# A change to a kernel

A Trainium2 kernel in raw Bass. Each change is traced through the code before it is run; then its result is given, and at the end why.

## The inputs

From the reference program:

~~~python
kernel_name = 'mk_perceiver_d2_seqx_r4_2c201e'
~~~

The reference program's inputs, by name, type and shape:

~~~text
x: float32 [1, 128, 256]
ctx_768: float32 [1, 12544, 192]
L0_xattn_Wq: float32 [256, 512]
L0_xattn_Wk: float32 [192, 512]
L0_xattn_Wv: float32 [192, 512]
L0_xattn_Wo: float32 [512, 256]
L0_xattn_bo: float32 [256]
L0_attn_Wq: float32 [256, 256]
L0_attn_Wk: float32 [256, 256]
L0_attn_Wv: float32 [256, 256]
L0_attn_Wo: float32 [256, 256]
L0_ffn_router_w: float32 [256, 16]
L0_ffn_router_b: float32 [16]
L0_ffn_w_gate: float32 [16, 256, 352]
L0_ffn_w_up: float32 [16, 256, 352]
L0_ffn_w_down: float32 [16, 352, 256]
L0_ffn_sw_gate: float32 [256, 352]
L0_ffn_sw_up: float32 [256, 352]
L0_ffn_sw_down: float32 [352, 256]
L1_xattn_Wq: float32 [256, 256]
L1_xattn_bq: float32 [256]
L1_xattn_Wk: float32 [192, 256]
L1_xattn_bk: float32 [256]
L1_xattn_Wv: float32 [192, 256]
L1_xattn_bv: float32 [256]
L1_xattn_Wo: float32 [256, 256]
L1_xattn_bo: float32 [256]
L1_attn_Wq: float32 [256, 256]
L1_attn_bq: float32 [256]
L1_attn_Wk: float32 [256, 256]
L1_attn_bk: float32 [256]
L1_attn_Wv: float32 [256, 256]
L1_attn_bv: float32 [256]
L1_attn_Wo: float32 [256, 256]
L1_attn_bo: float32 [256]
L1_attn_g1: float32 [256]
L1_attn_be1: float32 [256]
L1_attn_W1: float32 [256, 1024]
L1_attn_b1: float32 [1024]
L1_attn_W2: float32 [1024, 256]
L1_attn_b2: float32 [256]
L1_attn_g2: float32 [256]
L1_attn_be2: float32 [256]
L1_ffn_Wr: float32 [256, 8]
L1_ffn_W1: float32 [8, 256, 1024]
L1_ffn_b1: float32 [8, 1024]
L1_ffn_W2: float32 [8, 1024, 256]
L1_ffn_b2: float32 [8, 256]
~~~

## The kernel

This version passes the check below. Parts that the changes do not touch are left out, as marked.

~~~python
from contextlib import ExitStack
import numpy as np
import concourse.bass as bass
from concourse import mybir
F32 = mybir.dt.float32
F32R = mybir.dt.float32r
U32 = mybir.dt.uint32
BF16 = mybir.dt.bfloat16
ALU = mybir.AluOpType
ACT = mybir.ActivationFunctionType
AX = mybir.AxisListType.X
P = 128
D = 256
DK = 2
C = 192
CB = C - P
S = 12544
TILES = S // P
GT = 2
GROUPS = TILES // GT
GK = GT * P
RAW = 2 * GK
UNITS = 4
HEADS = (8, 16)
HD = (64, 16)
SLOTS = 2
# ... lines 27 to 29 left out
CAP = 20
# ... lines 31 to 33 left out
TOPK = 32
W1 = DK * F1T * P + F1T * D + F1T
QS = P + P + CB + 1
LOWEST = -3.0e38
def xq_offsets(layer):
    inner = HEADS[layer] * HD[layer]
    nb = inner // P
    at, o = {}, 0
    for name, n in ((("wq", DK * inner), ("wk", nb * QS)) if layer == 0 else
                    (("wq", DK * 512), ("wka", D), ("wkb", D), ("bk", D), ("bv", D), ("bq", UNITS))) + (
                    ("wva", inner), ("wvb", inner), ("wo", nb * D), ("bo", D)):
        at[name] = o
        o += n
    return at, o
XQ0, XQ0W = xq_offsets(0)
XQ1, XQ1W = xq_offsets(1)
CONST = {"ident": 0, "before": 128, "causal": 256, "mask2": 384, "mask8": 386, "iota": 394, "rb": 410, "rw": 426,
         "mask4": 458, "pick": 462}
CONSTW = 464
LA = {"wq": 0, "wk": 512, "wv": 1024, "wo": 1536}
LB = {"wq": 0, "wk": 512, "wv": 1024, "wo": 1536, "wr": 2048, "bqk": 2064, "bv": 2576, "bo": 2832,
      "g1": 3088, "be1": 3344, "b2": 3600, "g2": 3856, "be2": 4112, "b1": 4368}
LBW = 4376
FFW = DK * 1024 + F1T * D
def perceiver(nc, x_in, ctx_in, xq0_in, xq1_in, const_in, la_in, lb_in, ff_in, ex0_in, ex1_in, b2_in, k_mem, v_mem, out):
    with ExitStack() as stack:
        def sb(name, shape, dt=F32):
            return stack.enter_context(nc.sbuf_tensor(name, shape, dt))
        names = {}
        def sem(name):
            if name not in names:
                names[name] = stack.enter_context(nc.semaphore(name))
            return names[name]
        ps = stack.enter_context(nc.psum_tensor("ps", [P, 8, 512], F32))
# ... lines 68 to 79 left out
        probs = sb("probs", [P, W1])
        wide = sb("wide", [P, W1])
        run = wide[:, 0:2048]
# ... lines 83 to 99 left out
        ones = sb("ones", [P, CB])
        x = sb("x", [P, D])
        xn = sb("xn", [P, D])
        xt = sb("xt", [P, D])
        ya = sb("ya", [P, D])
        yb = sb("yb", [P, D])
        qt = sb("qt", [P, 512])
# ... lines 107 to 112 left out
        ident = cst[:, 0:128]
# ... lines 114 to 122 left out
        def tile_buffer(layer, slot, j):
            return 2 * slot + j if layer == 0 else j
        def front_bank(layer, q):
            return q if layer == 0 else 4 * q
        def back_bank(layer, q):
            return 4 + q if layer == 0 else 2
        def unit_halves(tile, odd, rows=slice(0, CB)):
            return tile[rows, :].rearrange("p (b w k) -> p w b k", w=2, k=GK)[:, odd]
        def chain(eng, name):
            count = [0]
            def link(ins):
                count[0] += 1
                ins.then_inc(sem(name), 1)
                eng.wait_ge(sem(name), count[0])
            return link
        def ctx_count(phase, slot, g):
            per_phase = (GROUPS + 1) // 2 if slot == 0 else GROUPS // 2
            return 16 * (phase * per_phase + 1) + 8 * (g - slot)
        def kv_count(slot, g):
            return 16 + 8 * (g - slot)
        def groups(eng, body):
            body(0, 0, True)
            body(1, 1, True)
            with eng.Fori(1, GROUPS // 2) as i:
                body(2 * i, 0, False)
                body(2 * i + 1, 1, False)
            body(GROUPS - 1, 0, False)
# ... lines 150 to 156 left out
            def load(layer, g, slot, first):
                if not first:
                    sp.wait_ge(sem(f"hi{layer}"), g - 1)
                sp.dma_start(raw[slot][:], ctx_in[g]).then_inc(sem(f"ctx{slot}"), 16)
            def load_all(g, slot, first):
                if not first:
                    sp.wait_ge(sem("split0"), g - 1)
                sp.dma_start(raw[slot][:], ctx_in[g]).then_inc(sem(f"ctx{slot}"), 16)
            def store_kv(g, slot):
                sp.wait_ge(sem("staged"), 2 * g + 2)
                at = slot * 1024
                sp.dma_start(v_mem[g], stage[:, at:at + 512]).then_inc(sem(f"kv_out{slot}"), 16)
                sp.dma_start(k_mem[g], stage[:, at + 512:at + 1024]).then_inc(sem(f"kv_out{slot}"), 16)
            def load_kv(g, slot, first):
                at = slot * 1024
                if not first:
                    sp.wait_ge(sem("kk"), g - 1)
                sp.dma_start(kv_sb[:, at + 512:at + 1024], k_mem[g]).then_inc(sem(f"k_in{slot}"), 16)
                if not first:
                    sp.wait_ge(sem("v_sb1"), (g - 1) * GT)
                sp.dma_start(kv_sb[:, at:at + 512], v_mem[g]).then_inc(sem(f"v_in{slot}"), 16)
            def max_row(layer):
                sp.wait_ge(sem("max_t"), layer + 1)
                sp.dma_start(scr[CB:CB + 1, 0:HEADS[layer] * P], m_t[0:HEADS[layer], :]).then_inc(sem("max_row"), 16)
# ... lines 181 to 215 left out
        def _(pool):
            def load0(e, slot):
                pool.dma_start(ring[:, slot * W0:(slot + 1) * W0], ex0_in[e]).then_inc(sem(f"ring{slot}"), 16)
            one = ones[:, 0:1].to_broadcast([P, GK])
            def round_hi(g, slot, first):
                pool.wait_ge(sem(f"ctx{slot}"), ctx_count(0, slot, g))
                if not first:
                    pool.wait_ge(sem("s1b_0"), (g - 1) * GT * UNITS1[0])
                pool.tensor_tensor(t_e[slot][0:CB, :], raw[slot][0:CB, GK:2 * GK], one[0:CB], ALU.mult)
                pool.tensor_tensor(t_ha[slot][:], raw[slot][:, 0:GK], one, ALU.mult).then_inc(sem("hi0"), 1)
            def split_all(g, slot, first):
                pool.wait_ge(sem(f"ctx{slot}"), ctx_count(2, slot, g))
                if not first:
                    pool.wait_ge(sem("v1"), g - 1)
                r = raw[slot]
                pool.tensor_tensor(t_e[slot][0:CB, :], r[0:CB, GK:2 * GK], one[0:CB], ALU.mult)
                pool.tensor_tensor(t_ha[slot][:], r[:, 0:GK], one, ALU.mult)
                pool.tensor_tensor(t_b[slot][:], r[:, GK:2 * GK], one, ALU.mult).then_inc(sem("part1"), 1)
                pool.wait_ge(sem("part1"), 2 * g + 1)
                pool.tensor_tensor(t_la[slot][:], r[:, 0:GK], t_ha[slot][:].bitcast(F32), ALU.subtract)\
                    .then_inc(sem("part1"), 1)
                pool.wait_ge(sem("part1"), 2 * g + 2)
                pool.tensor_tensor(t_b[slot][CB:P, :], r[CB:P, GK:2 * GK], t_b[slot][CB:P, :].bitcast(F32),
                                   ALU.subtract).then_inc(sem("hi1"), 1)
                pool.wait_ge(sem("hi1"), g + 1)
            pool.wait_ge(sem("ones"), 1)
            groups(pool, round_hi)
            pool.wait_ge(sem("shift"), 1)
            pool.dma_start(wlb[:, 0:2048], la_in).then_inc(sem("la_loaded"), 16)
            pool.dma_start(wx1[:], xq1_in).then_inc(sem("xq1_loaded"), 16)
            pool.dma_start(b2[:], b2_in).then_inc(sem("b2_loaded"), 16)
            for e in range(4):
                load0(e, e)
            pool.wait_ge(sem("x_done"), 1)
            pool.dma_start(wa[:, 0:FFW], ff_in).then_inc(sem("ff_loaded"), 16)
            pool.wait_ge(sem("x_done"), 2)
            pool.dma_start(wlb[:], lb_in).then_inc(sem("lb_loaded"), 16)
            with pool.Fori(0, 3) as i:
                for k in range(4):
                    pool.wait_ge(sem("down0"), 4 * i + k + 1)
                    load0(4 * i + k + 4, k)
            pool.wait_ge(sem("down0"), 13)
            load0(16, 0)
            pool.wait_ge(sem("split0"), GROUPS)
            pool.wait_ge(sem("pv0"), 2 * TILES)
            groups(pool, split_all)
            pool.wait_ge(sem("lanes"), 2)
            for s in range(SLOTS):
                pool.memset(ke[s][CB:CB + 1, :].bitcast(F32), 1.0).then_inc(sem("ke_ones"), 1)
            pool.wait_ge(sem("down0"), E0 + 1)
            pool.wait_ge(sem("shift"), 2)
            pool.dma_start(ring[:, 0:W1], ex1_in[0]).then_inc(sem("big0"), 16)
            pool.dma_start(ring[:, W1:2 * W1], ex1_in[1]).then_inc(sem("big1"), 16)
            pool.wait_ge(sem("x_done"), 4)
            pool.dma_start(probs[:], ex1_in[2]).then_inc(sem("big2"), 16)
            pool.dma_start(wide[:], ex1_in[3]).then_inc(sem("big3"), 16)
            big = (ring[:, 0:W1], ring[:, W1:2 * W1], probs[:], wide[:])
            for e in range(4, E1):
                pool.wait_ge(sem("down1"), e - 3)
                pool.dma_start(big[e % 4], ex1_in[e]).then_inc(sem(f"big{e % 4}"), 16)
        @block.scalar
        def _(act):
            def root(n):
                act.wait_ge(sem("var"), n + 1)
                act.activation(stat[:, n, 9:10], stat[:, n, 8:9], ACT.Sqrt).then_inc(sem("std"), 1)
            def keep_half(layer, t, q, first):
                units, depth = UNITS1[layer], DEPTH1[layer]
                if not first:
                    act.wait_ge(sem(f"run{layer}"), t - depth + 1)
                for u in range(units):
                    act.wait_ge(sem(f"s1b_{layer}"), t * units + u + 1)
                    c = (q * units + u) * 512
                    act.copy(half16[:, c:c + 512], ps[:, back_bank(layer, q) + u, :]).then_inc(sem(f"half{layer}"), 1)
# ... lines 289 to 304 left out
            def keep_keys(g, slot, first):
                act.wait_ge(sem("k1"), g + 1)
                if not first:
                    act.wait_ge(sem("s1b_1"), (g - 1) * GT * UNITS1[1])
                act.copy(ke[slot][:, 0:512], ps[:, 6, :]).then_inc(sem("keys1"), 1)
                if not first:
                    act.wait_ge(sem(f"kv_out{slot}"), 2 * kv_count(slot, g - 2))
                act.copy(stage[:, slot * 1024 + 512:(slot + 1) * 1024], ps[:, 6, :]).then_inc(sem("staged"), 1)
            def keep_values(g, slot):
                act.wait_ge(sem("v1"), g + 1)
                act.copy(stage[:, slot * 1024:slot * 1024 + 512], ps[:, 7, :]).then_inc(sem("staged"), 1)
            def pass1(layer):
                def body(g, slot, first, last=False):
                    if layer == 1 and not last:
                        keep_keys(g + 1, 1 - slot, first and slot == 0)
                    for j in range(GT):
                        q = tile_buffer(layer, slot, j)
                        keep_half(layer, g * GT + j, q, first and (slot == 0 or layer == 0))
                        if layer == 1 and j == 0 and not last:
                            keep_values(g + 1, 1 - slot)
# ... lines 325 to 333 left out
            def pass2(layer):
                def body(g, slot, first):
                    for j in range(GT):
                        exps(layer, g * GT + j, j, first and slot == 0)
                groups(act, body)
            def cross(layer):
                root(3 * layer)
                pass1(layer)
                if layer == 1:
                    act.copy(q_ha[:], q_all).then_inc(sem("q_hi"), 1)
                pass2(layer)
# ... lines 345 to 356 left out
            def silu(e, par):
                act.wait_ge(sem("up0"), e + 1)
                if not (isinstance(e, int) and e < 2):
                    act.wait_ge(sem("hid0"), e - 1)
                act.activation(probs[:, par * 1024:par * 1024 + 384], ps[:, par, 0:384], ACT.Silu)\
                   .then_inc(sem("silu"), 1)
            for e in range(5):
# ... lines 364 to 383 left out
            act.activation(sm[:, 16:24], sm[:, 0:8], ACT.Exp).then_inc(sem("prob_r"), 1)
            big = (ring[:, 0:W1], ring[:, W1:2 * W1], probs[:], wide[:])
            for e in range(E1):
                act.wait_ge(sem("up1"), e + 1)
                if e >= 2:
                    act.wait_ge(sem("down1"), e - 1)
                for m in range(F1T):
                    last = act.activation(wa[:, (e % 2) * 1024 + m * P:(e % 2) * 1024 + (m + 1) * P],
                                          ps[:, 2 * (e % 2) + m // 4, (m % 4) * P:(m % 4 + 1) * P], ACT.Gelu,
                                          bias=big[e % 4][:, W1 - F1T + m:W1 - F1T + m + 1])
                last.then_inc(sem("gelu1"), 1)
        @block.tensor
        def _(pe):
            def turn_x(n, k, src):
                pe.wait_ge(sem("xn"), n + 1)
                pe.transpose(ps[:, 7, 0:128], src[:, 0:128], ident)
                pe.transpose(ps[:, 7, 128:256], src[:, 128:256], ident).then_inc(sem("xt_psum"), 1)
                pe.wait_ge(sem("xt"), k + 1)
            def mm(o, l, r, k, n, **more):
                return pe.matmul(o, l, r, start=(k == 0), stop=(k == n - 1), **more)
            def fold():
                pe.wait_ge(sem("wq0_loaded"), 16)
                inner = HEADS[0] * HD[0]
                for b in range(4):
                    for k in range(DK):
                        c = XQ0["wq"] + k * inner + b * P
                        last = mm(ps[:, 0, b * P:(b + 1) * P], wa[:, c:c + P], xt[:, k * P:(k + 1) * P], k, DK)
                last.then_inc(sem("q_psum"), 1)
                pe.wait_ge(sem("q_diag"), 1)
                pe.wait_ge(sem("xq0_loaded"), 16)
                for c in range(2):
                    for part, (o, m) in enumerate(((0, P), (P, P), (2 * P, CB + 1))):
                        for b in range(2 * c, 2 * c + 2):
                            last = mm(ps[0:m, 1 + 3 * c + part, (b % 2) * 256:(b % 2) * 256 + 256],
                                      wa[:, XQ0["wk"] + b * QS + o:XQ0["wk"] + b * QS + o + m],
                                      scr[:, b * 256:(b + 1) * 256], 0, 1)
                    last.then_inc(sem("q_folded"), 1)
                pe.wait_ge(sem("q_chunk"), 2)
            def queries1():
                pe.wait_ge(sem("xq1_loaded"), 16)
                for u in range(UNITS):
                    for k in range(DK):
                        c = XQ1["wq"] + k * 512 + u * P
                        last = mm(ps[:, 0, u * P:(u + 1) * P], wx1[:, c:c + P], xt[:, k * P:(k + 1) * P], k, DK)
                last.then_inc(sem("q_psum"), 1)
            def keys1(g, slot, first):
# ... lines 430 to 433 left out
                for b in range(2):
                    o = ps[:, 6, b * GK:(b + 1) * GK]
                    ws = slice(b * P, (b + 1) * P)
                    mm(o, wk_ha[:, ws], t_ha[slot][:], 0, 5)
                    mm(o, wk_la[:, ws], t_ha[slot][:], 1, 5)
# ... lines 439 to 442 left out
            def values1(g, slot, first):
                if not first:
                    pe.wait_ge(sem("staged"), 2 * g)
                for j in range(GT):
                    ks = slice(j * P, (j + 1) * P)
                    o = ps[:, 7, j * D:(j + 1) * D]
                    mm(o, t_ha[slot][:, ks], wv_ha[:, 0:D], 0, 5)
                    mm(o, t_ha[slot][:, ks], wv_la[:, 0:D], 1, 5)
                    mm(o, t_la[slot][:, ks], wv_ha[:, 0:D], 2, 5)
                    mm(o, t_b[slot][:, ks], wv_hb[:, 0:D], 3, 5)
                    last = mm(o, t_b[slot][0:CB, ks], wv_lb[:, 0:D], 4, 5)
                last.then_inc(sem("v1"), 1)
            def cross(layer):
                heads = HEADS[layer]
                units2 = heads // 4
                turn_x(3 * layer, 3 * layer, xn)
                if layer == 0:
                    fold()
                else:
                    queries1()
                def scores1(g, slot, first, after=False):
                    if layer == 0:
                        pe.wait_ge(sem("hi0"), g + 1)
                    else:
                        if not after:
                            keys1(g + 1, 1 - slot, False)
                        pe.wait_ge(sem("keys1"), g + 1)
                    units, depth = UNITS1[layer], DEPTH1[layer]
                    for j in range(GT):
                        t = g * GT + j
                        q = tile_buffer(layer, slot, j)
                        ks = slice(j * P, (j + 1) * P)
                        fresh = first and t < depth
                        for n in range(2 * units):
                            cs = slice(n * 512, (n + 1) * 512)
                            if n >= units:
                                u = n - units
# ... lines 480 to 499 left out
                if layer == 1:
                    keys1(0, 0, True)
                    values1(0, 0, True)
                    pe.wait_ge(sem("q_diag"), 2)
                scores1(0, 0, True)
                scores1(1, 1, True)
                with pe.Fori(1, GROUPS // 2) as i:
                    scores1(2 * i, 0, False)
                    scores1(2 * i + 1, 1, False)
                scores1(GROUPS - 1, 0, False, True)
                def turn_lanes(heads, bank):
                    for n, h in enumerate(heads):
                        last = pe.transpose(ps[:, bank + n // 4, (n % 4) * P:(n % 4 + 1) * P],
                                            run[:, h * P:(h + 1) * P], ident)
                    return last
                pe.wait_ge(sem(f"front{layer}"), TILES)
                turn_lanes(range(heads // 2), (2, 6)[layer]).then_inc(sem("lanes_f"), 1)
                pe.wait_ge(sem("lanes"), layer + 1)
                turn_lanes(range(heads // 2, heads), (3, 0)[layer]).then_inc(sem("lanes_t"), 1)
                pe.wait_ge(sem("max_q"), layer + 1)
                pe.transpose(ps[0:heads, 4, 0:P], sm[:, 0:heads], ident).then_inc(sem("max_psum"), 1)
                def values(t, j, slot, skip):
                    if not skip:
                        pe.wait_ge(sem("v_sb0"), t - 1)
                    ks = slice(j * P, (j + 1) * P)
                    o = ps[:, v_bank[j], :]
                    mm(o, t_ha[slot][:, ks], wv_ha[:], 0, 5)
                    mm(o, t_ha[slot][:, ks], wv_la[:], 1, 5)
                    mm(o, t_la[slot][:, ks], wv_ha[:], 2, 5)
                    mm(o, t_b[slot][:, ks], wv_hb[:], 3, 5)
                    mm(o, t_b[slot][0:CB, ks], wv_lb[:], 4, 5).then_inc(sem("v_psum0"), 1)
                def scores2(t, j, slot, u, skip):
                    n = t * units2 + u
                    if not skip:
                        pe.wait_ge(sem(f"exp{layer}"), n + 1 - units2)
                    ks = slice(j * P, (j + 1) * P)
                    cs = slice(u * 512, (u + 1) * 512)
                    o = ps[:, s_bank[layer][u], :]
                    if layer == 0:
# ... lines 539 to 545 left out
                    else:
                        us = slice(u * GK + j * P, u * GK + (j + 1) * P)
                        mm(o, kk[slot][:, us], q_ha[:, cs], 0, 2)
                        if skip and u == 0:
# ... lines 550 to 553 left out
                def products(t, j, slot, u, start, stop):
# ... lines 555 to 557 left out
                    for k in range(4):
                        h = 4 * u + k
                        e = probs[:, j * 2048 + h * P:j * 2048 + (h + 1) * P]
                        if layer == 0:
                            last = pe.matmul(ps[64 * (k % 2):64 * (k % 2) + 64, 4, (h // 2) * P:(h // 2 + 1) * P],
                                             v_sb[j][:, h * 64:(h + 1) * 64], e,
                                             start=(start and h < 2), stop=stop, skip_group_check=True)
                        else:
                            last = pe.matmul(ps[32 * k:32 * k + 32, 4, u * P:(u + 1) * P], v_sb[j][:, h * 32:(h + 1) * 32],
                                             e, start=(start and u == 0), stop=stop, skip_group_check=True)
                    last.then_inc(sem(f"pv{layer}"), 1)
                def step(g, slot, j, first=False, last=False):
                    t = g * GT + j
                    ns, nj = (slot, 1) if j == 0 else (1 - slot, 0)
                    if j == 1 and not last:
                        pe.wait_ge(sem("split0" if layer == 0 else "kk"), g + 2)
                    if layer == 0 and not last:
                        values(t + 1, nj, ns, first and slot == 0 and j == 0)
                    for u in range(units2):
                        if not last:
                            scores2(t + 1, nj, ns, u, False)
                    for u in range(units2):
                        products(t, j, slot, u, first and slot == 0 and j == 0, last)
                def pair(g, slot, first):
                    step(g, slot, 0, first)
                    step(g, slot, 1, first)
                pe.wait_ge(sem("split0" if layer == 0 else "kk"), 1)
                if layer == 0:
                    values(0, 0, 0, True)
                for u in range(units2):
                    scores2(0, 0, 0, u, True)
                pair(0, 0, True)
                pair(1, 1, True)
                with pe.Fori(1, GROUPS // 2) as i:
                    pair(2 * i, 0, False)
                    pair(2 * i + 1, 1, False)
                step(GROUPS - 1, 0, 0)
                step(GROUPS - 1, 0, 1, last=True)
            pe.wait_ge(sem("const_loaded"), 16)
            cross(0)
            pe.wait_ge(sem("lsum"), TILES)
            for h in range(8):
                last = pe.matmul(ps[64 * (h % 2):64 * (h % 2) + 64, 5, (h // 2) * P:(h // 2 + 1) * P], ones[:],
                                 run[:, h * P:(h + 1) * P], start=(h < 2), stop=True, skip_group_check=True)
            last.then_inc(sem("den_psum"), 1)
            pe.wait_ge(sem("ot"), 1)
            for b in range(4):
                last = mm(ps[:, 6, 0:D], qt[:, b * P:(b + 1) * P], wa[:, XQ0["wo"] + b * D:XQ0["wo"] + (b + 1) * D], b, 4)
            last.then_inc(sem("y"), 1)
            turn_x(1, 1, xn)
            pe.wait_ge(sem("la_loaded"), 16)
            for i, name in enumerate(("wq", "wk")):
                for b in range(2):
                    for k in range(DK):
                        c = LA[name] + k * D + b * P
                        mm(ps[:, 0, i * D + b * P:i * D + (b + 1) * P], wlb[:, c:c + P], xt[:, k * P:(k + 1) * P], k, DK)
            for k in range(DK):
                last = mm(ps[:, 1, 0:D], xt[:, k * P:(k + 1) * P], wlb[:, LA["wv"] + k * D:LA["wv"] + (k + 1) * D], k, DK)
            last.then_inc(sem("qkv_psum"), 1)
            pe.wait_ge(sem("k_diag"), 1)
            for c in range(4):
                mm(ps[:, 2 + c, :], qt[:, (c // 2) * P:(c // 2 + 1) * P], probs[:, c * 512:(c + 1) * 512], 0, 1)\
                    .then_inc(sem("s_a"), 1)
            for c in range(4):
                pe.wait_ge(sem("prob_a"), c + 1)
                for h in range(4 * c, 4 * c + 4):
                    last = pe.transpose(ps[:, 2 + c, (h % 4) * P:(h % 4 + 1) * P], run[:, h * P:(h + 1) * P], ident)
                last.then_inc(sem("pt_psum"), 1)
            for c in range(4):
                pe.wait_ge(sem("pt"), c + 1)
                for h in range(4 * c, 4 * c + 4):
                    last = mm(ps[:, 6, h * 16:(h + 1) * 16], scr[:, h * P:(h + 1) * P], ya[:, h * 16:(h + 1) * 16], 0, 1)
            last.then_inc(sem("o_a"), 1)
            def project(n, src, w, at):
                pe.wait_ge(sem("head_out"), n + 1)
                pe.transpose(ps[:, 7, 0:128], src[:, 0:128], ident)
                pe.transpose(ps[:, 7, 128:256], src[:, 128:256], ident).then_inc(sem("head_t_psum"), 1)
                pe.wait_ge(sem("head_t"), n + 1)
                for k in range(DK):
                    last = mm(ps[:, 5, 0:D], xt[:, k * P:(k + 1) * P], w[:, at + k * D:at + (k + 1) * D], k, DK)
                last.then_inc(sem("y"), 1)
            project(0, yb, wlb, LA["wo"])
            turn_x(2, 2, xn)
            for k in range(DK):
                last = mm(ps[:, 6, 0:E0], xt[:, k * P:(k + 1) * P], cst[:, CONST["rw"] + k * E0:CONST["rw"] + (k + 1) * E0], k, DK)
            last.then_inc(sem("router"), 1)
            def up0(e, slot, par):
                first = isinstance(e, int)
                pe.wait_ge(sem(f"ring{slot}"), 16 * (e // 4 + 1) if first else 4 * (e - slot) + 16)
                if not (first and e < 2):
                    pe.wait_ge(sem("hid0"), e - 1)
                w = ring[:, slot * W0:(slot + 1) * W0]
                for i in range(2):
                    for m in range(F0T):
                        for k in range(DK):
                            c = (i * DK + k) * F0T * P + m * P
                            last = mm(ps[:, 2 * i + par, m * P:(m + 1) * P], w[:, c:c + P], xt[:, k * P:(k + 1) * P], k, DK)
                last.then_inc(sem("up0"), 1)
            def down0(e, slot, par):
                pe.wait_ge(sem("hid0"), e + 1)
                if not (isinstance(e, int) and e < 2):
                    pe.wait_ge(sem("acc0"), e - 1)
                w = ring[:, slot * W0 + 4 * F0T * P:(slot + 1) * W0]
                for m in range(F0T):
                    last = mm(ps[:, 4 + par, 0:D], probs[:, 2048 + par * 1024 + m * P:2048 + par * 1024 + (m + 1) * P],
                              w[:, m * D:(m + 1) * D], m, F0T)
                last.then_inc(sem("down0"), 1)
            up0(0, 0, 0)
            pe.wait_ge(sem("chosen"), 1)
            pe.matmul(ps[:, 6, 32:32 + E0], cst[:, CONST["before"]:CONST["before"] + P], sm[:, 64:64 + E0],
                      start=True, stop=True).then_inc(sem("rank"), 1)
            for e in range(1, 5):
                up0(e, e % 4, e % 2)
# ... lines 671 to 677 left out
            pe.wait_ge(sem("o_sb"), 1)
            for u in range(4):
                last = pe.transpose(ps[:, 5, u * P:(u + 1) * P], qt[:, u * P:(u + 1) * P], ident)
            last.then_inc(sem("o_t"), 1)
            project(1, yb, wx1, XQ1["wo"])
            turn_x(4, 4, xn)
            pe.wait_ge(sem("lb_loaded"), 16)
            for i, name in enumerate(("wq", "wk", "wv")):
                for k in range(DK):
                    last = mm(ps[:, i // 2, (i % 2) * D:(i % 2) * D + D], xt[:, k * P:(k + 1) * P],
                              wlb[:, LB[name] + k * D:LB[name] + (k + 1) * D], k, DK)
            last.then_inc(sem("qkv_psum"), 1)
            pe.wait_ge(sem("unit_qk"), 1)
            for b in range(2):
                mm(ps[:, 2, b * P:(b + 1) * P], qt[:, D + b * P:D + (b + 1) * P], ya[:, b * P:(b + 1) * P], 0, 1)
            for b in range(2):
                last = pe.transpose(ps[:, 3, b * P:(b + 1) * P], qt[:, b * P:(b + 1) * P], ident)
            last.then_inc(sem("kv_psum"), 1)
            pe.wait_ge(sem("kv"), 1)
            for b in range(2):
                last = mm(ps[:, 4, b * P:(b + 1) * P], raw[0][:, b * P:(b + 1) * P], raw[0][:, D + b * P:D + (b + 1) * P], 0, 1)
            last.then_inc(sem("lin_psum"), 1)
            pe.wait_ge(sem("lin"), 1)
            for b in range(2):
                last = mm(ps[:, 5, 0:D], yb[:, b * P:(b + 1) * P], wlb[:, LB["wo"] + b * D:LB["wo"] + (b + 1) * D], b, 2)
            last.then_inc(sem("y"), 1)
            turn_x(5, 5, ya)
            pe.wait_ge(sem("ff_loaded"), 16)
            for m in range(F1T):
                for k in range(DK):
                    last = mm(ps[:, m // 4, (m % 4) * P:(m % 4 + 1) * P], wa[:, k * 1024 + m * P:k * 1024 + (m + 1) * P],
                              xt[:, k * P:(k + 1) * P], k, DK)
            last.then_inc(sem("ff_up"), 1)
            pe.wait_ge(sem("ff_hid"), 1)
            for m in range(F1T):
                last = mm(ps[:, 5, 0:D], raw[m // 4][:, (m % 4) * P:(m % 4 + 1) * P],
                          wa[:, 2048 + m * D:2048 + (m + 1) * D], m, F1T)
            last.then_inc(sem("y"), 1)
            turn_x(7, 6, xn)
            for k in range(DK):
                last = mm(ps[:, 6, 0:E1], xt[:, k * P:(k + 1) * P], wlb[:, LB["wr"] + k * E1:LB["wr"] + (k + 1) * E1], k, DK)
            last.then_inc(sem("router"), 1)
            big = (ring[:, 0:W1], ring[:, W1:2 * W1], probs[:], wide[:])
            def up1(e):
                pe.wait_ge(sem(f"big{e % 4}"), 16 * (e // 4 + 1))
                if e >= 2:
                    pe.wait_ge(sem("gelu1"), e - 1)
                for m in range(F1T):
                    for k in range(DK):
                        c = k * F1T * P + m * P
                        last = mm(ps[:, 2 * (e % 2) + m // 4, (m % 4) * P:(m % 4 + 1) * P], big[e % 4][:, c:c + P],
                                  xt[:, k * P:(k + 1) * P], k, DK)
                last.then_inc(sem("up1"), 1)
            def down1(e):
                pe.wait_ge(sem("gelu1"), e + 1)
                if e >= 2:
                    pe.wait_ge(sem("acc1"), e - 1)
                for m in range(F1T):
                    c = DK * F1T * P + m * D
                    last = mm(ps[:, 4 + e % 2, 0:D], wa[:, (e % 2) * 1024 + m * P:(e % 2) * 1024 + (m + 1) * P],
                              big[e % 4][:, c:c + D], m, F1T)
                last.then_inc(sem("down1"), 1)
            up1(0)
            pe.wait_ge(sem("scores_r"), 1)
            pe.transpose(ps[0:E1, 6, 128:256], sm[:, 32:32 + E1], ident).then_inc(sem("scores_t"), 1)
            up1(1)
            pe.wait_ge(sem("picked"), 1)
            pe.transpose(ps[:, 6, 256:256 + E1], sel[:, 3 * P:4 * P], ident[0:E1, 0:E1])
            pe.wait_ge(sem("b2_loaded"), 16)
            mm(ps[:, 7, 0:D], sel[:, 3 * P:4 * P], b2[:], 0, 1).then_inc(sem("weights_psum"), 1)
# ... lines 748 to 752 left out
        def _(dve):
            link = chain(dve, "dve_step")
            dve.wait_ge(sem("x_loaded"), 16)
            def norm(n, src, dst, eps, scale=None, shift=None):
                link(dve.bn_stats(stat[:, n, 0:6], src[:]))
                link(dve.bn_aggr(stat[:, n, 6:8], stat[:, n, 0:6]))
                dve.tensor_scalar(stat[:, n, 8:9], stat[:, n, 7:8], eps, None, ALU.add).then_inc(sem("var"), 1)
                dve.wait_ge(sem("std"), n + 1)
                link(dve.reciprocal(stat[:, n, 10:11], stat[:, n, 9:10]))
                last = dve.tensor_scalar(dst[:], src[:], stat[:, n, 6:7], stat[:, n, 10:11], ALU.subtract, ALU.mult)
                if scale is not None:
                    link(last)
                    link(dve.tensor_tensor(dst[:], dst[:], scale, ALU.mult))
                    last = dve.tensor_tensor(dst[:], dst[:], shift, ALU.add)
                last.then_inc(sem("xn"), 1)
                dve.wait_ge(sem("xn"), n + 1)
            def take_xt(k):
                dve.wait_ge(sem("xt_psum"), k + 1)
                dve.tensor_copy(xt[:], ps[:, 7, 0:D]).then_inc(sem("xt"), 1)
            def spread(ap, n):
                return ap.unsqueeze(2).to_broadcast([P, ap.shape[1], n])
            def fold():
                for s in range(SLOTS):
                    link(dve.memset(t_e[s][CB:CB + 2, :].bitcast(F32), 1.0))
                dve.memset(ones[:], 1.0).then_inc(sem("ones"), 1)
                clear_maxima(0)
                dve.wait_ge(sem("const_loaded"), 16)
                dve.wait_ge(sem("q_psum"), 1)
                link(dve.tensor_scalar(qt[:], ps[:, 0, :], float(HD[0]) ** -0.5, None, ALU.mult))
                for b in range(4):
                    last = dve.tensor_tensor(
                        scr[:, b * 2 * P:(b + 1) * 2 * P].rearrange("p (h q) -> p h q", h=2),
                        qt[:, b * P:(b + 1) * P].unsqueeze(1).to_broadcast([P, 2, P]),
                        spread(cst[:, CONST["mask2"]:CONST["mask2"] + 2], P), ALU.mult)
                last.then_inc(sem("q_diag"), 1)
                for c in range(2):
                    dve.wait_ge(sem("q_folded"), c + 1)
                    b = 1 + 3 * c
                    cs = slice(c * 512, (c + 1) * 512)
                    dve.tensor_copy(q_ha[:, cs], ps[:, b, :])
                    dve.tensor_copy(q_b[:, cs], ps[:, b + 1, :])
                    link(dve.tensor_copy(q_he[0:CB + 1, cs], ps[0:CB + 1, b + 2, :]))
                    dve.tensor_tensor(q_la[:, cs], ps[:, b, :], q_ha[:, cs].bitcast(F32), ALU.subtract)
                    dve.tensor_tensor(q_le[0:CB, cs], ps[0:CB, b + 2, :], q_he[0:CB, cs].bitcast(F32), ALU.subtract)\
                       .then_inc(sem("q_chunk"), 1)
# ... lines 798 to 812 left out
            def clear1():
                for q in (q_la, q_b):
                    dve.memset(q[CB:P, 0:512].bitcast(F32), 0.0)
                    dve.memset(q[0:CB, 512:1024].bitcast(F32), 0.0)
                for i in range(2):
                    link(dve.memset(v_sb[i][:], 0.0))
                    link(dve.memset(v_sb[i][:].rearrange("p (h w) -> p h w", w=32)[:, :, 16:17], 1.0))
                clear_maxima(1)
            def clear_maxima(layer):
                half = HEADS[layer] * 64
                dve.memset(run[:, 0:half], LOWEST)
                link(dve.memset(half16[:, 2048:2048 + half], LOWEST))
            def value_his(n, va, vb):
                link(dve.tensor_copy(wv_ha[:, 0:n], va))
                link(dve.tensor_copy(wv_hb[:, 0:n], vb))
            def value_los(n, va, vb):
                link(dve.tensor_tensor(wv_la[:, 0:n], va, wv_ha[:, 0:n].bitcast(F32), ALU.subtract))
                link(dve.tensor_tensor(wv_lb[:, 0:n], vb[0:CB, :], wv_hb[0:CB, 0:n].bitcast(F32), ALU.subtract))
# ... lines 831 to 845 left out
            def cross(layer):
# ... lines 847 to 856 left out
                def maxima(g, slot, first):
                    for j in range(GT):
# ... lines 859 to 868 left out
                        if not (first and slot == 0 and j == 0):
                            dve.wait_ge(sem(f"run{layer}"), t)
                        dve.tensor_tensor(run16, half16[:, q * half:(q + 1) * half], run16, ALU.max)\
                           .then_inc(sem(f"run{layer}"), 1)
                groups(dve, maxima)
                dve.wait_ge(sem(f"run{layer}"), TILES)
                dve.tensor_copy(run[:, half:2 * half], run16).then_inc(sem("lanes"), 1)
                if layer == 0:
                    va, vb = wa[:, XQ0["wva"]:XQ0["wva"] + 512], wa[:, XQ0["wvb"]:XQ0["wvb"] + 512]
# ... lines 878 to 906 left out
                def keep_values(g, slot, j, first):
                    if j == 0:
                        dve.wait_ge(sem(f"v_in{slot}"), kv_count(slot, g))
                    t = g * GT + j
                    if not first:
                        dve.wait_ge(sem("pv1"), (t - 1) * units2)
                    v = kv_sb[:, slot * 1024 + j * D:slot * 1024 + (j + 1) * D]
                    dve.tensor_copy(v_sb[j][:].rearrange("p (h w) -> p h w", w=32)[:, :, 0:16],
                                    v.rearrange("p (h d) -> p h d", h=16)).then_inc(sem("v_sb1"), 1)
# ... lines 916 to 931 left out
                def sum_lanes(t, j, first):
                    dve.wait_ge(sem("exp0"), (t + 1) * units2)
                    e = probs[:, j * 2048:j * 2048 + 1024]
                    if first:
                        dve.tensor_copy(run[:, 0:1024], e).then_inc(sem("lsum"), 1)
                    else:
                        dve.wait_ge(sem("lsum"), t)
                        dve.tensor_tensor(run[:, 0:1024], run[:, 0:1024], e, ALU.add).then_inc(sem("lsum"), 1)
                def tile(g, slot, j, first):
                    if layer == 0:
                        sum_lanes(g * GT + j, j, first and j == 0)
                    else:
                        keep_values(g, slot, j, first)
                def body(g, slot, first, last=False):
                    start = first and slot == 0
                    tile(g, slot, 0, start)
                    if not last:
                        (split if layer == 0 else keep_keys)(g + 1, 1 - slot, start)
                    tile(g, slot, 1, start)
                (split if layer == 0 else keep_keys)(0, 0, True)
                dve.wait_ge(sem("max_row"), 16 * (layer + 1))
                if layer == 0:
                    dve.tensor_tensor(q_le[CB:CB + 1, 0:1024], q_he[CB:CB + 1, :].bitcast(F32),
                                      scr[CB:CB + 1, 0:1024], ALU.subtract).then_inc(sem("shift"), 1)
                else:
                    dve.tensor_scalar(q_le[CB:CB + 1, :], scr[CB:CB + 1, :], -1.0, None, ALU.mult).then_inc(sem("shift"), 1)
                body(0, 0, True)
                body(1, 1, True)
                with dve.Fori(1, GROUPS // 2) as i:
                    body(2 * i, 0, False)
                    body(2 * i + 1, 1, False)
                body(GROUPS - 1, 0, False, True)
                dve.wait_ge(sem(f"pv{layer}"), TILES * units2)
            def add_y(n, bank, bias):
                dve.wait_ge(sem("y"), n + 1)
                link(dve.tensor_tensor(ya[:], ps[:, bank, 0:D], bias, ALU.add))
                dve.tensor_tensor(x[:], x[:], ya[:], ALU.add).then_inc(sem("x_done"), 1)
            def head_t(n):
                dve.wait_ge(sem("head_t_psum"), n + 1)
                dve.tensor_copy(xt[:], ps[:, 7, 0:D]).then_inc(sem("head_t"), 1)
            cross(0)
            dve.wait_ge(sem("den_psum"), 1)
            link(dve.reciprocal(probs[:, 0:512], ps[:, 5, :]))
            dve.tensor_tensor(qt[:], ps[:, 4, :], probs[:, 0:512], ALU.mult).then_inc(sem("ot"), 1)
            add_y(0, 6, wa[:, XQ0["bo"]:XQ0["bo"] + D])
            dve.wait_ge(sem("x_done"), 1)
            norm(1, x, xn, 1e-5)
            take_xt(1)
            dve.wait_ge(sem("qkv_psum"), 1)
            link(dve.tensor_scalar(qt[:, 0:D], ps[:, 0, 0:D], 0.25, None, ALU.mult))
            link(dve.tensor_copy(qt[:, D:2 * D], ps[:, 0, D:2 * D]))
            link(dve.tensor_copy(ya[:], ps[:, 1, 0:D]))
            for b in range(2):
                last = dve.tensor_tensor(probs[:, b * 1024:(b + 1) * 1024].rearrange("p (h q) -> p h q", h=8),
                                         qt[:, D + b * P:D + (b + 1) * P].unsqueeze(1).to_broadcast([P, 8, P]),
                                         spread(cst[:, CONST["mask8"]:CONST["mask8"] + 8], P), ALU.mult)
            last.then_inc(sem("k_diag"), 1)
# ... lines 989 to 991 left out
            value_los(D, wx1[:, XQ1["wva"]:XQ1["wva"] + D], wx1[:, XQ1["wvb"]:XQ1["wvb"] + D])
            run3 = run.rearrange("p (h n) -> p h n", h=16)
            causal = cst[:, CONST["causal"]:CONST["causal"] + P].unsqueeze(1).to_broadcast([P, 4, P])
            for c in range(4):
# ... lines 996 to 1001 left out
            link(dve.tensor_reduce(sm[:, 16:32], run3, AX, ALU.add))
            link(dve.reciprocal(sm[:, 32:48], sm[:, 16:32]))
            dve.wait_ge(sem("o_a"), 1)
            dve.tensor_tensor(yb[:].rearrange("p (h d) -> p h d", h=16), ps[:, 6, 0:D].rearrange("p (h d) -> p h d", h=16),
# ... lines 1006 to 1044 left out
            def hidden0(e, par):
                dve.wait_ge(sem("silu"), e + 1)
                if not (isinstance(e, int) and e < 2):
                    dve.wait_ge(sem("down0"), e - 1)
                dve.tensor_tensor(probs[:, 2048 + par * 1024:2048 + par * 1024 + 384], ps[:, 2 + par, 0:384],
                                  probs[:, par * 1024:par * 1024 + 384], ALU.mult).then_inc(sem("hid0"), 1)
            def sum0(e, par):
                dve.wait_ge(sem("down0"), e + 1)
                if isinstance(e, int) and e == 0:
                    dve.tensor_tensor(ya[:], ps[:, 4, 0:D], xn[:], ALU.add).then_inc(sem("acc0"), 1)
                    return
                dve.wait_ge(sem("acc0"), e)
                w = sm[:, 175 + e:176 + e] if isinstance(e, int) else sm[:, bass.ds(e + 175, 1)]
                dve.scalar_tensor_tensor(ya[:], ps[:, 4 + par, 0:D], w, ya[:], ALU.mult, ALU.add)\
                   .then_inc(sem("acc0"), 1)
# ... lines 1060 to 1069 left out
            dve.wait_ge(sem("acc0"), E0 + 1)
            dve.tensor_tensor(x[:], x[:], ya[:], ALU.add).then_inc(sem("x_done"), 1)
            dve.wait_ge(sem("x_done"), 3)
            cross(1)
            dve.tensor_copy(qt[:], ps[:, 4, :]).then_inc(sem("o_sb"), 1)
            dve.wait_ge(sem("o_t"), 1)
            heads = ps[:, 5, :].rearrange("p (h w) -> p h w", w=32)
# ... lines 1077 to 1083 left out
            def lb(name, n=D):
                return wlb[:, LB[name]:LB[name] + n]
# ... lines 1086 to 1089 left out
            link(dve.tensor_tensor(ya[:], ps[:, 1, 0:D], lb("bv"), ALU.add))
            dve.tensor_scalar(raw[1][:, 0:512], qt[:], 0.0, None, ALU.min).then_inc(sem("elu_in"), 1)
            dve.wait_ge(sem("elu_exp"), 1)
            link(dve.tensor_scalar(raw[0][:, 0:512], raw[1][:, 0:512], -1.0, None, ALU.add))
# ... lines 1094 to 1118 left out
            norm(6, yb, ya, 1e-12, lb("g2"), lb("be2"))
            dve.tensor_tensor(x[:], x[:], ya[:], ALU.add).then_inc(sem("x_done"), 1)
            dve.wait_ge(sem("x_done"), 5)
            norm(7, x, xn, 1e-5)
# ... lines 1123 to 1142 left out
            dve.wait_ge(sem("acc1"), E1)
            dve.tensor_copy(ya[:], x[:]).then_inc(sem("result"), 1)
def tiles(w, n=P):
    k = w.shape[0] // n
    return w.reshape(k, n, w.shape[1]).transpose(1, 0, 2).reshape(n, -1)
def rows(v):
    return np.broadcast_to(np.asarray(v).reshape(1, -1), (P, np.asarray(v).size))
def twice(w):
    u = w.reshape(w.shape[0], UNITS, 1, CB)
    return np.broadcast_to(u, (w.shape[0], UNITS, 2, CB)).reshape(w.shape[0], -1)
def xq0_pack(wq, wk, wv, wo, bo):
    nb = wq.shape[1] // P
    kt = wk.T.reshape(nb, P, C)
    kt = np.concatenate([kt[:, :, 0:P], kt[:, :, P:], kt[:, :, P:], kt[:, :, P:], np.zeros((nb, P, 1), wk.dtype)], 2)
    return np.concatenate([tiles(wq), kt.transpose(1, 0, 2).reshape(P, -1), wv[0:P], np.concatenate([wv[P:], wv[P:]], 0),
                           tiles(wo), rows(bo)], 1)
def xq1_pack(wq, wk, wv, wo, bo, bq, bk, bv):
    return np.concatenate([tiles(twice(wq)), wk[0:P], np.concatenate([wk[P:], wk[P:]], 0), rows(bk),
                           rows(bv), twice(bq.reshape(1, -1)).reshape(UNITS, P).T, wv[0:P],
                           np.concatenate([wv[P:], wv[P:]], 0), tiles(wo), rows(bo)], 1)
def constants():
    p = np.arange(P)
    f = np.float32
    return (np.eye(P, dtype=f), (p[:, None] < p[None, :]).astype(f),
            np.where(p[None, :] > p[:, None], f(-1e30), f(0)).astype(f),
            (p[:, None] // 64 == np.arange(2)[None, :]).astype(f),
            (p[:, None] // 16 == np.arange(8)[None, :]).astype(f),
            np.broadcast_to(np.arange(E0, dtype=f)[None, :], (P, E0))), (
            (p[:, None] % 64 // 16 == np.arange(4)[None, :]).astype(f),
            (p[:, None] == CB + np.arange(2)[None, :]).astype(f))
def kernel(**inputs):
# ... lines 1174 to 1180 left out
    first, last = constants()
    def wide_f(w):
        return np.concatenate([w, np.zeros((*w.shape[:-1], F0T * P - F0), w.dtype)], -1)
    def expert0(g, u, d):
        dp = np.concatenate([d, np.zeros((F0T * P - F0, D), d.dtype)], 0)
        return np.concatenate([tiles(wide_f(g)), tiles(wide_f(u)), tiles(dp)], 1)
# ... lines 1187 to 1209 left out
    for name, v in arrays.items():
        v = np.ascontiguousarray(v)
        given[name] = v
        aps.append(nc.dram_tensor(name, v.shape, mybir.dt.from_np(v.dtype), kind="ExternalInput").ap())
    out = nc.dram_tensor("out", (P, D), F32, kind="ExternalOutput").ap()
    k_mem = nc.dram_tensor("k_mem", (GROUPS, P, 2 * GK), F32).ap()
    v_mem = nc.dram_tensor("v_mem", (GROUPS, P, 2 * GK), F32).ap()
# ... lines 1217 to 1220 left out
~~~

## The check

Each version is built for the chip and then run in the instruction-level simulator with its race detector on. The run must end, and the outputs must be finite and agree with the reference within bounds. A version can fail by a data race, a semaphore race, a deadlock, NaN or inf, wrong values, a read of memory that it has not written, or a refusal by the build. The simulator fills memory that was never written with NaN and refuses most reads of bytes that still belong to an earlier tile. The race detector takes semaphore waits and drains, with what follows from them, as order. Queue order serves between TensorE's matmuls and transposes, except in the row-tile case below; on another engine it does not order a compute instruction's write after an earlier compute instruction's read, whatever the distance. It also counts as data races, when nothing orders them, two engines on one PSUM bank and 32-partition quadrant, reads included; two matmuls from different row tiles of one tiling mode into one bank and quadrant; and two Pool instructions in which different Q7 cores both read or both write the same 16 partitions, the cores being counted from each operand's start partition. A wait on an engine's compute instruction covers its earlier compute instructions. Most reads of SBUF or PSUM bytes last written under another tensor's name are refused, padding included.

## Change 1, to the kernel above

~~~diff
--- before.py
+++ after.py
@@ -394,10 +394,15 @@
                 last.then_inc(sem("gelu1"), 1)
         @block.tensor
         def _(pe):
-            def turn_x(n, k, src):
+            def keep_warm(n):
+                for _ in range(n):
+                    pe.matmul(ps[:, 7, 384:512], ident, ident, start=True, stop=True)
+            def turn_x(n, k, src, fill=10):
+                keep_warm(fill)
                 pe.wait_ge(sem("xn"), n + 1)
                 pe.transpose(ps[:, 7, 0:128], src[:, 0:128], ident)
                 pe.transpose(ps[:, 7, 128:256], src[:, 128:256], ident).then_inc(sem("xt_psum"), 1)
+                keep_warm(2)
                 pe.wait_ge(sem("xt"), k + 1)
             def mm(o, l, r, k, n, **more):
                 return pe.matmul(o, l, r, start=(k == 0), stop=(k == n - 1), **more)
@@ -455,7 +460,7 @@
             def cross(layer):
                 heads = HEADS[layer]
                 units2 = heads // 4
-                turn_x(3 * layer, 3 * layer, xn)
+                turn_x(3 * layer, 3 * layer, xn, fill=(0, 11)[layer])
                 if layer == 0:
                     fold()
                 else:
@@ -516,6 +521,7 @@
                 turn_lanes(range(heads // 2), (2, 6)[layer]).then_inc(sem("lanes_f"), 1)
                 pe.wait_ge(sem("lanes"), layer + 1)
                 turn_lanes(range(heads // 2, heads), (3, 0)[layer]).then_inc(sem("lanes_t"), 1)
+                keep_warm((4, 8)[layer])
                 pe.wait_ge(sem("max_q"), layer + 1)
                 pe.transpose(ps[0:heads, 4, 0:P], sm[:, 0:heads], ident).then_inc(sem("max_psum"), 1)
                 def values(t, j, slot, skip):
@@ -581,6 +587,7 @@
                 def pair(g, slot, first):
                     step(g, slot, 0, first)
                     step(g, slot, 1, first)
+                keep_warm((4, 12)[layer])
                 pe.wait_ge(sem("split0" if layer == 0 else "kk"), 1)
                 if layer == 0:
                     values(0, 0, 0, True)
@@ -599,9 +606,11 @@
             for h in range(8):
                 last = pe.matmul(ps[64 * (h % 2):64 * (h % 2) + 64, 5, (h // 2) * P:(h // 2 + 1) * P], ones[:],
                                  run[:, h * P:(h + 1) * P], start=(h < 2), stop=True, skip_group_check=True)
-            last.then_inc(sem("den_psum"), 1)
-            pe.wait_ge(sem("ot"), 1)
+                if h % 2 == 1:
+                    last.then_inc(sem("den_psum"), 1)
+            keep_warm(4)
             for b in range(4):
+                pe.wait_ge(sem("ot"), b + 1)
                 last = mm(ps[:, 6, 0:D], qt[:, b * P:(b + 1) * P], wa[:, XQ0["wo"] + b * D:XQ0["wo"] + (b + 1) * D], b, 4)
             last.then_inc(sem("y"), 1)
             turn_x(1, 1, xn)
@@ -614,10 +623,12 @@
             for k in range(DK):
                 last = mm(ps[:, 1, 0:D], xt[:, k * P:(k + 1) * P], wlb[:, LA["wv"] + k * D:LA["wv"] + (k + 1) * D], k, DK)
             last.then_inc(sem("qkv_psum"), 1)
+            keep_warm(14)
             pe.wait_ge(sem("k_diag"), 1)
             for c in range(4):
                 mm(ps[:, 2 + c, :], qt[:, (c // 2) * P:(c // 2 + 1) * P], probs[:, c * 512:(c + 1) * 512], 0, 1)\
                     .then_inc(sem("s_a"), 1)
+            keep_warm(5)
             for c in range(4):
                 pe.wait_ge(sem("prob_a"), c + 1)
                 for h in range(4 * c, 4 * c + 4):
@@ -629,9 +640,11 @@
                     last = mm(ps[:, 6, h * 16:(h + 1) * 16], scr[:, h * P:(h + 1) * P], ya[:, h * 16:(h + 1) * 16], 0, 1)
             last.then_inc(sem("o_a"), 1)
             def project(n, src, w, at):
+                keep_warm(4)
                 pe.wait_ge(sem("head_out"), n + 1)
                 pe.transpose(ps[:, 7, 0:128], src[:, 0:128], ident)
                 pe.transpose(ps[:, 7, 128:256], src[:, 128:256], ident).then_inc(sem("head_t_psum"), 1)
+                keep_warm(2)
                 pe.wait_ge(sem("head_t"), n + 1)
                 for k in range(DK):
                     last = mm(ps[:, 5, 0:D], xt[:, k * P:(k + 1) * P], w[:, at + k * D:at + (k + 1) * D], k, DK)
@@ -687,33 +700,37 @@
                     last = mm(ps[:, i // 2, (i % 2) * D:(i % 2) * D + D], xt[:, k * P:(k + 1) * P],
                               wlb[:, LB[name] + k * D:LB[name] + (k + 1) * D], k, DK)
             last.then_inc(sem("qkv_psum"), 1)
+            keep_warm(26)
             pe.wait_ge(sem("unit_qk"), 1)
             for b in range(2):
                 mm(ps[:, 2, b * P:(b + 1) * P], qt[:, D + b * P:D + (b + 1) * P], ya[:, b * P:(b + 1) * P], 0, 1)
             for b in range(2):
                 last = pe.transpose(ps[:, 3, b * P:(b + 1) * P], qt[:, b * P:(b + 1) * P], ident)
             last.then_inc(sem("kv_psum"), 1)
+            keep_warm(4)
             pe.wait_ge(sem("kv"), 1)
             for b in range(2):
                 last = mm(ps[:, 4, b * P:(b + 1) * P], raw[0][:, b * P:(b + 1) * P], raw[0][:, D + b * P:D + (b + 1) * P], 0, 1)
             last.then_inc(sem("lin_psum"), 1)
+            keep_warm(2)
             pe.wait_ge(sem("lin"), 1)
             for b in range(2):
                 last = mm(ps[:, 5, 0:D], yb[:, b * P:(b + 1) * P], wlb[:, LB["wo"] + b * D:LB["wo"] + (b + 1) * D], b, 2)
             last.then_inc(sem("y"), 1)
-            turn_x(5, 5, ya)
+            turn_x(5, 5, ya, fill=14)
             pe.wait_ge(sem("ff_loaded"), 16)
             for m in range(F1T):
                 for k in range(DK):
                     last = mm(ps[:, m // 4, (m % 4) * P:(m % 4 + 1) * P], wa[:, k * 1024 + m * P:k * 1024 + (m + 1) * P],
                               xt[:, k * P:(k + 1) * P], k, DK)
             last.then_inc(sem("ff_up"), 1)
+            keep_warm(8)
             pe.wait_ge(sem("ff_hid"), 1)
             for m in range(F1T):
                 last = mm(ps[:, 5, 0:D], raw[m // 4][:, (m % 4) * P:(m % 4 + 1) * P],
                           wa[:, 2048 + m * D:2048 + (m + 1) * D], m, F1T)
             last.then_inc(sem("y"), 1)
-            turn_x(7, 6, xn)
+            turn_x(7, 6, xn, fill=24)
             for k in range(DK):
                 last = mm(ps[:, 6, 0:E1], xt[:, k * P:(k + 1) * P], wlb[:, LB["wr"] + k * E1:LB["wr"] + (k + 1) * E1], k, DK)
             last.then_inc(sem("router"), 1)
@@ -970,9 +987,11 @@
                 dve.wait_ge(sem("head_t_psum"), n + 1)
                 dve.tensor_copy(xt[:], ps[:, 7, 0:D]).then_inc(sem("head_t"), 1)
             cross(0)
-            dve.wait_ge(sem("den_psum"), 1)
-            link(dve.reciprocal(probs[:, 0:512], ps[:, 5, :]))
-            dve.tensor_tensor(qt[:], ps[:, 4, :], probs[:, 0:512], ALU.mult).then_inc(sem("ot"), 1)
+            for b in range(4):
+                dve.wait_ge(sem("den_psum"), b + 1)
+                bs = slice(b * P, (b + 1) * P)
+                link(dve.reciprocal(probs[:, bs], ps[:, 5, bs]))
+                dve.tensor_tensor(qt[:, bs], ps[:, 4, bs], probs[:, bs], ALU.mult).then_inc(sem("ot"), 1)
             add_y(0, 6, wa[:, XQ0["bo"]:XQ0["bo"] + D])
             dve.wait_ge(sem("x_done"), 1)
             norm(1, x, xn, 1e-5)
~~~

### Trace

1. The hunks, in the diff's order.
   - `keep_warm(n)` is new: n matmuls of `ident` by `ident` into `ps[:, 7, 384:512]`, with no semaphore.
   - `turn_x` gains `fill` matmuls before the `xn` wait and two more between its `xt_psum` increment and its `xt` wait.
   - `cross` passes `fill` 0 for layer 0 and 11 for layer 1. It also gains `keep_warm` before the `max_q` wait and before the `split0`/`kk` wait.
   - The denominator loop now increments `den_psum` after h = 1, 3, 5, 7. `keep_warm(4)` follows it, and the `wo` loop waits `ot` for b+1 (bank 6, `qt`, `wa`).
   - Layer A attention gains `keep_warm(14)` after `qkv_psum` and `keep_warm(5)` after the `s_a` matmuls.
   - `project` gains four matmuls before `head_out` and two between `head_t_psum` and `head_t`.
   - Layer B attention gains calls of 26, 4, 2 and 8, and `fill` 14 and 24 for two `turn_x` calls.
   - The vector side splits reciprocal and product into four column blocks of `ps[:, 5, bs]`, `ps[:, 4, bs]`, `probs` and `qt`, with four `ot` increments.

2. Legality of the filler. `ident` is `cst[:, 0:128]`, an SBUF tensor, so the matmul has K = 128, M = 128, N = 128. The output is 128 fp32 columns, 384 to 511, inside the 512 columns of bank 7. TensorE writes to PSUM. The first filler comes inside `cross(0)`, behind `pe.wait_ge(sem("const_loaded"), 16)`, so the operand has been loaded. No build objection appears.

3. Does the filler damage transposed data in columns 0 to 255 of bank 7? With `start=True` it clears written-bits over the bank, not data, by the Trainium skill's PSUM page. `start=True` also means it overwrites only its own columns. The transposed numbers stay intact, so wrong values by arithmetic do not arise here.

4. Filler against the reader of bank 7, first trip. In `turn_x(0, 0, xn, fill=0)` the leading call issues nothing. Then come
   `pe.transpose(ps[:, 7, 128:256], ...).then_inc(sem("xt_psum"), 1)`, `keep_warm(2)`, and only then `pe.wait_ge(sem("xt"), k + 1)`.
   The vector side is `dve.wait_ge(sem("xt_psum"), k + 1)` followed by `dve.tensor_copy(xt[:], ps[:, 7, 0:D]).then_inc(sem("xt"), 1)`.
   With k = 0, the copy is released as soon as `xt_psum` is 1. At that moment the two fillers are next on the TensorE queue with no wait before them.

5. Is there any order between those fillers and the copy? The copy waits for the second transpose, which precedes the fillers. The fillers carry no increment, and the copy's wait counts only the second transpose ahead of them, so the copy does not wait for them. The `xt` wait stands after the fillers, so they do not wait for the copy. No edge exists in either direction.

6. Do disjoint columns save it? The filler writes columns 384 to 511 on all 128 partitions, and the copy reads columns 0 to 255 on all 128 partitions. Both are in bank 7 and share all four quadrants. The PSUM page says that two engines on one bank and quadrant collide even at disjoint columns, and the check counts this as a data race. So the pair is a bank conflict. The call of `take_xt(0)` lies in left-out lines of `cross`. The same pair is fully printed, however, for `turn_x(1, 1, xn)` and `take_xt(1)`, with k = 1 and count 2.

7. The leading fillers. At `turn_x(1, ...)` ten matmuls go to bank 7 before the `xn` wait. The printed earlier reader is the copy of `take_xt(0)`, which TensorE has waited for through `xt` at 1. In `turn_x(2, ...)` the previous reader is `head_t(0)`, covered by `head_t` at 1. The leading fillers of `turn_x(2, ...)` close on that wait; before those of `turn_x(1, ...)` ScalarE's layer 0 `keep_half` copies also read bank 7, through `back_bank`, and are likely ordered through `lanes`.

8. `project`, same shape as step 4. `head_t_psum` is incremented by the second transpose, two fillers follow, and then comes the `head_t` wait. Meanwhile `dve.tensor_copy(xt[:], ps[:, 7, 0:D])` in `head_t` waits only for `head_t_psum`. Bank 7 is again written by TensorE and read by VectorE with no order: a second instance, met later.

9. Fillers inside `cross`. For layer 1, `keep_values` on ScalarE reads `ps[:, 7, :]`. The filler of 8 comes after `lanes` at 2. VectorE raises that only after all its `run1` steps, which consume ScalarE copies issued after the last bank 7 copy. A wait on an engine's compute instruction covers its earlier compute instructions, so this appears ordered, as far as the printed `pass1` lines show. Whether layer 0's `v_bank` or `s_bank` includes bank 7 is in left-out lines and is not guessed at.

10. The denominator split. h = 0 and h = 1 write columns 0 to 127 of bank 5 on partitions 0 to 63 and 64 to 127, and h = 1 raises `den_psum` to 1. VectorE then passes its wait for b = 0 and reads `ps[:, 5, 0:128]` on all partitions. TensorE goes on to h = 2 with no wait, writing `ps[0:64, 5, 128:256]`. That is the same bank and quadrants 0 and 1, and nothing orders the two. Block b = 1 races likewise with h = 4 and h = 5, and b = 2 with h = 6 and h = 7. Only b = 3 has no denominator matmul left behind it. This is a further bank conflict.

11. The `ot` side. The counts run 1 to 4, one per block, and the `wo` loop waits 1 to 4. Block b of `qt` is read while VectorE writes block b+1, at disjoint columns. The `wo` output is bank 6 while VectorE reads banks 4 and 5. `add_y(0, 6, ...)` waits for `y`, raised after the last `wo` matmul. No deadlock: VectorE needs only `den_psum`, and all four of its increments are issued before TensorE's first `ot` wait.

12. The remaining fillers. Those of 14 and 5 around layer A's `k_diag` and `prob_a`, and of 26, 4, 2 and 8 in layer B, write bank 7. The printed vector reads there are in other banks (0 and 1 after `qkv_psum`). Earlier bank 7 copies are covered by the `xt` waits. No additional printed conflict arises.

13. Weighing. Operands, counts and values close. Three unordered bank sharings remain: `turn_x` in bank 7, the denominator split in bank 5, and `project` in bank 7. The first met is the pair of fillers after the first `xt_psum` increment, against the copy into `xt`. It has no ordering edge on any schedule, and `turn_x(1, ...)` repeats it in fully printed lines. The forecast is a data race on a PSUM bank.

Verdict before the run: it fails with a data race (chance of passing: 3 in 100).

### Result

The version failed with a data race.

~~~text
PsumBankConflict: PSUM bank conflict (core 0): DVE READ(ps) and the earlier PE WRITE(ps) both use PSUM bank 7, partitions 0-31, and nothing orders them: the earlier instruction is PE instruction #4 and engine DVE is only synchronized with PE instructions through #2.
Prior Instruction I-1179 :  PE Matmult out=[dt.float32@ps_set+3968:[[4096, 128], [1, 128]]] in=[dt.float32@cst_set:[[464, 128], [1, 128]], dt.float32@cst_set:[[464, 128], [1, 128]]] start_tensor_calc=True stop_tensor_calc=True tile_size=(128, 128) tile_position=(0, 0) 
Current Instruction I-3143 : DVE TensorCopy wait:S[xt_psum]>=1 out=[dt.float32@xt_set:[[256, 128], [1, 256]]] in=[dt.float32@ps_set+3584:[[4096, 128], [1, 256]]]  update:S[xt]++1
~~~

## Trying a fix

Steps 4 to 6 found this fault: offset 3968 is bank 7, column 384; the copy reads from 3584; transposes are PE #1 and #2, the second filler #4. Steps 8 and 10 share it. Step 9 missed layer 1's `turn_lanes`, whose second four heads occupy bank 7.

~~~diff
--- before.py
+++ after.py
@@ -395,7 +395,7 @@
         @block.tensor
         def _(pe):
-            def keep_warm(n):
+            def keep_warm(n, bank=7):
                 for _ in range(n):
-                    pe.matmul(ps[:, 7, 384:512], ident, ident, start=True, stop=True)
+                    pe.matmul(ps[:, bank, 384:512], ident, ident, start=True, stop=True)
             def turn_x(n, k, src, fill=10):
                 keep_warm(fill)
@@ -403,5 +403,5 @@
                 pe.transpose(ps[:, 7, 0:128], src[:, 0:128], ident)
                 pe.transpose(ps[:, 7, 128:256], src[:, 128:256], ident).then_inc(sem("xt_psum"), 1)
-                keep_warm(2)
+                keep_warm(2, 6)
                 pe.wait_ge(sem("xt"), k + 1)
             def mm(o, l, r, k, n, **more):
@@ -522,5 +522,5 @@
                 pe.wait_ge(sem("lanes"), layer + 1)
                 turn_lanes(range(heads // 2, heads), (3, 0)[layer]).then_inc(sem("lanes_t"), 1)
-                keep_warm((4, 8)[layer])
+                keep_warm((4, 8)[layer], 5)
                 pe.wait_ge(sem("max_q"), layer + 1)
                 pe.transpose(ps[0:heads, 4, 0:P], sm[:, 0:heads], ident).then_inc(sem("max_psum"), 1)
@@ -605,6 +605,6 @@
             pe.wait_ge(sem("lsum"), TILES)
             for h in range(8):
-                last = pe.matmul(ps[64 * (h % 2):64 * (h % 2) + 64, 5, (h // 2) * P:(h // 2 + 1) * P], ones[:],
-                                 run[:, h * P:(h + 1) * P], start=(h < 2), stop=True, skip_group_check=True)
+                last = pe.matmul(ps[64 * (h % 2):64 * (h % 2) + 64, h // 2, (h // 2) * P:(h // 2 + 1) * P], ones[:],
+                                 run[:, h * P:(h + 1) * P], start=True, stop=True, skip_group_check=True)
                 if h % 2 == 1:
                     last.then_inc(sem("den_psum"), 1)
@@ -645,5 +645,5 @@
                 pe.transpose(ps[:, 7, 0:128], src[:, 0:128], ident)
                 pe.transpose(ps[:, 7, 128:256], src[:, 128:256], ident).then_inc(sem("head_t_psum"), 1)
-                keep_warm(2)
+                keep_warm(2, 6)
                 pe.wait_ge(sem("head_t"), n + 1)
                 for k in range(DK):
@@ -991,5 +991,5 @@
                 dve.wait_ge(sem("den_psum"), b + 1)
                 bs = slice(b * P, (b + 1) * P)
-                link(dve.reciprocal(probs[:, bs], ps[:, 5, bs]))
+                link(dve.reciprocal(probs[:, bs], ps[:, b, bs]))
                 dve.tensor_tensor(qt[:, bs], ps[:, 4, bs], probs[:, bs], ALU.mult).then_inc(sem("ot"), 1)
             add_y(0, 6, wa[:, XQ0["bo"]:XQ0["bo"] + D])
~~~

Fillers during the copies go to bank 6, whose earlier readers precede `xn` or `head_out`. Those after `lanes_t` use bank 5, clear of lane banks 2, 3 or 6, 7, 0, 1. Denominator block b gets bank b, with every matmul starting its own quadrants; each `den_psum` count stays. The new risk is an unseen reader of banks 0 to 3, 5 or 6 in left-out lines, likely already ordered by `lsum`, `lanes` or the same waits. A pass is likely. Chance of passing: 84 in 100.

The patched version passed the check.

The run confirms the repair in the simulator; the patched version was not run on a chip. It cures the fault by giving fillers and denominator blocks separate banks, adds no wait and keeps the change's overlap. No hunk was tested alone, so the `turn_lanes` one is not proven. That bank 6's earlier readers precede `xn` or `head_out` rests partly on left-out lines, as does the order of any earlier readers of banks 0 to 3 and 5. No further printed place needs mending.

## Why change 1 failed

By the check and the Trainium skill's PSUM page, two engines on one bank and quadrant conflict even at disjoint columns, unless something orders them. Before the change TensorE's next instruction after raising `xt_psum` or `head_t_psum` was the wait for the copy, and `den_psum` was raised only after the last denominator matmul. On a chip, by the same page, accesses that overlap raise `PSUM_COLLISION` and colliding reads mostly return wrong data; whether these overlap in time was not run.

The trace in hindsight. The forecast was right, and steps 4 to 6 decided it.

Step 7 is false in "The printed earlier reader is the copy of `take_xt(0)`": the helper and `take_xt(1)` are printed, but the call of `take_xt(0)` is left out, as step 6 had said. Its closure and step 9 also lean on left-out lines.

Step 9 misses a printed use of bank 7, so step 13's "Operands, counts and values close" and its count of three are not borne out by the printed lines. For layer 1 `turn_lanes(range(heads // 2), (2, 6)[layer])` puts eight transposes in banks 6 and 7, the eighth at columns 384 to 511 of bank 7. The filler of 8 overwrites those columns with no printed wait for their reader, which is in left-out lines.

The faults in `project` and the denominator split were not reached by the failing run. The patched version has neither: the fillers behind `xt_psum` and `head_t_psum` write bank 6, and each pair of denominator matmuls has its own bank, `h // 2`, read as `ps[:, b, bs]`. It also moves the filler after `lanes_t` to bank 5, away from the lanes.

To carry over. When filler matmuls are added, or a producer is split to signal early, check every PSUM bank TensorE writes between the increment and the wait that covers the released engine's access against the bank that engine reads or writes, and against results there still unread; disjoint columns do not help within one quadrant.
